# A change to a kernel

A Trainium2 kernel in raw Bass. Each change is traced through the code before it is run; then its result is given, and at the end why.

## The inputs

The reference program's inputs, by name, type and shape:

~~~text
L0_attn_x: float32 [8, 512, 128]
L0_attn_Wq: float32 [128, 128]
L0_attn_bq: float32 [128]
L0_attn_Wk: float32 [128, 128]
L0_attn_bk: float32 [128]
L0_attn_Wv: float32 [128, 128]
L0_attn_bv: float32 [128]
L0_attn_Wo: float32 [128, 128]
L0_attn_bo: float32 [128]
L0_ffn_g1: float32 [128]
L0_ffn_be1: float32 [128]
L0_ffn_mix_w: float32 [128, 128]
L0_ffn_mix_b: float32 [128]
L0_ffn_g2: float32 [128]
L0_ffn_be2: float32 [128]
L0_ffn_router_w: float32 [128, 8]
L0_ffn_w1: float32 [8, 128, 512]
L0_ffn_b1: float32 [8, 512]
L0_ffn_w2: float32 [8, 512, 128]
L0_ffn_b2: float32 [8, 128]
L0_c: float32 [8, 128]
L0_wmod: float32 [128, 768]
L1_attn_phase: float32 [4, 128]
L1_attn_Wq: float32 [128, 512]
L1_attn_bq: float32 [512]
L1_attn_Wk: float32 [128, 512]
L1_attn_bk: float32 [512]
L1_attn_Wv: float32 [128, 512]
L1_attn_bv: float32 [512]
L1_attn_Wo: float32 [512, 128]
L1_attn_bo: float32 [128]
L1_ffn_Wqkv: float32 [6, 128, 3072]
L1_ffn_q_scale: float32 [6, 64]
L1_ffn_k_scale: float32 [6, 64]
L1_ffn_Wo: float32 [6, 1024, 128]
L1_ffn_ln_g: float32 [6, 128]
L1_ffn_ln_b: float32 [6, 128]
L1_ffn_W1: float32 [6, 128, 682]
L1_ffn_b1: float32 [6, 682]
L1_ffn_W2: float32 [6, 341, 128]
L1_ffn_b2: float32 [6, 128]
L1_c: float32 [8, 128]
L1_wmod: float32 [128, 768]
~~~

## The kernel

This version passes the check below. Parts that the changes do not touch are left out, as marked.

~~~python
from contextlib import ExitStack
import numpy as np
import concourse.bass as bass
from concourse import mybir
F32 = mybir.dt.float32
BF16 = mybir.dt.bfloat16
ACT = mybir.ActivationFunctionType
ALU = mybir.AluOpType
AX_X = mybir.AxisListType.X
B, T, D = 8, 512, 128
P = 128
TT = T // P
EPS = 1e-5
BANK = 512
# ... lines 15 to 18 left out
DEPTH, H2, HD2, WIN = 6, 16, 64, 32
INNER = H2 * HD2
QK_SCALE = 8.0
DI = 341
PADW = WIN + 1
XW = PADW + T
LN_RANGE = 2.0 ** 20
def constants():
# ... lines 27 to 31 left out
    half = HD0 // 2
# ... lines 33 to 46 left out
    c["lower"] = np.broadcast_to(np.tril(np.ones((E0, E0), f), -1).reshape(1, -1), (P, E0 * E0)).copy()
    t = np.arange(P) % TB
    c["mask1"] = np.where(t[:, None] == t[None, :], 0, NEG).astype(f)
    q = (np.arange(P) % WIN)[:, None]
    k = np.arange(2 * WIN)[None, :]
    ok = (q <= k) & (q >= k - WIN)
    first = ok & ((np.arange(P)[:, None] >= 64) | (k >= WIN))
# ... lines 54 to 60 left out
    power = ((tok - T // 2) / f(WIN // 2)).astype(f)
# ... lines 62 to 77 left out
    def sb(self, ctx, name, shape, dt=F32):
        return ctx.enter_context(self.nc.sbuf_tensor(name, shape, dt))
# ... lines 80 to 83 left out
def prelude(core, A, C):
# ... lines 85 to 92 left out
    with ExitStack() as ctx:
# ... lines 94 to 102 left out
        px = core.ps(ctx, "px", [P, 4, BANK])
        pm = core.ps(ctx, "pm", [P, 2, BANK])
        pw = core.ps(ctx, "pw", [P, 2, BANK])
        names = ["L0_attn_Wq", "L0_attn_Wk", "L0_attn_Wv", "L0_attn_Wo"]
        NSMALL = 6 + 2 + 2 + 4 + 4
        with nc.Block() as block:
# ... lines 109 to 127 left out
            def _(pe):
# ... lines 129 to 141 left out
                for l in range(2):
                    for j in range(6):
                        at = (l * 6 + j) * B
                        mm = pe.matmul(pm[:, 1, at:at + B], wmod[:, l, P * j:P * j + P], sct[:, l, :],
                                       start=True, stop=True)
                mm.then_inc(mod_done, 1)
# ... lines 148 to 155 left out
            def _(act):
# ... lines 157 to 166 left out
                for n in range(B * TT // 4):
                    act.wait_ge(turned, n + 1)
                    act.activation(S.xr[:, n, :], px[:, n % 4, :], ACT.Identity).then_inc(taken, 1)
# ... lines 170 to 197 left out
def norm_stage(core, source, target, scale, shift, batches=B, shifted_from=None):
# ... lines 199 to 203 left out
    def stage(before):
        with ExitStack() as ctx:
            pc = core.ps(ctx, tag + "_pc", [P, U, BANK])
            pv = core.ps(ctx, tag + "_pv", [P, U, BANK])
# ... lines 208 to 254 left out
def attention0(core):
    nc, S = core.nc, core
    names = ("proj_done rope_step q_ready parts_step v_done v_ready rep_done rep_taken score_done max_ready maxt_done "
             "part_step rows_ready gated st_done exp_done pv_done o_ready ot_done onorm_step of_done of_ready y_done "
             "x_ready hs_ready zeroed sel_ready").split()
    sm = {n: core.sem("a0_" + n) for n in names}
# ... lines 261 to 264 left out
    KR = NP * NP * HD0
# ... lines 266 to 269 left out
    with ExitStack() as ctx:
# ... lines 271 to 288 left out
        ring = core.ps(ctx, "a0_ring", [P, 4, BANK])
        og = core.ps(ctx, "a0_og", [P, 2, BANK])
        t1 = core.ps(ctx, "a0_t1", [P, BANK])
        t2 = core.ps(ctx, "a0_t2", [P, BANK])
        with nc.Block() as block:
# ... lines 294 to 300 left out
            def _(pool):
# ... lines 302 to 306 left out
                with pool.Fori(0, B - 1) as b:
                    pool.wait_ge(sm["v_done"], b + 1)
# ... lines 309 to 321 left out
            def _(pe):
# ... lines 323 to 328 left out
                def one(b, last):
                    pe.wait_ge(sm["onorm_step"], b * 8 + 1)
                    for c in range(TT):
                        mm = pe.matmul(t1[:, P * c:P * c + P], hs[:, P * c:P * c + P], S.w0[:, 2, :], start=True, stop=True)
                    mm.then_inc(sm["v_done"], 1)
                    def stack(h):
# ... lines 335 to 339 left out
                        for x in range(2):
                            if h and x:
                                pe.wait_ge(sm["rep_taken"], (b * H0 + h) * 2)
                            for i in range(NP):
                                mm = pe.matmul(og[0:KR, x, :], sel[:, x, i, h, :], parts[:, i, x, :], start=(i == 0),
                                               stop=(i == NP - 1))
                            mm.then_inc(sm["rep_done"], 1)
                    def largest(h):
                        pe.wait_ge(sm["rep_taken"], (b * H0 + h) * 2 + 2)
                        for c in range(TT):
# ... lines 350 to 352 left out
                            pe.matmul(ring[:, n % 4, :], qs[0:KR, 0, h, P * c:P * c + P], qs[0:KR, 1, h, :], start=True,
                                      stop=True).then_inc(sm["score_done"], 1)
                    pe.wait_ge(sm["exp_done"], b * NE + 1)
                    def turn_maxima(half):
                        pe.wait_ge(sm["max_ready"], b * NE + NE // 2 * (half + 1))
                        if half == 0:
                            pe.wait_ge(sm["x_ready"], b + 1)
# ... lines 360 to 372 left out
                    def scores(n):
# ... lines 374 to 378 left out
                        pe.matmul(ring[:, n % 4, :], qs[0:KM, 1, GH * g + j, P * c:P * c + P], qs[0:KM, 0, GH * g + j, :],
# ... lines 380 to 418 left out
                    pe.matmul(t2[:, :], S.w0[:, 3, :], of[:, :], start=True, stop=True).then_inc(sm["y_done"], 1)
# ... lines 420 to 424 left out
            def _(act):
                def one(b, last):
                    def copy_out(g):
# ... lines 428 to 430 left out
                        act.activation(os_[:, g % 2, :], og[:, g % 2, :], ACT.Identity).then_inc(sm["o_ready"], 1)
                    for h in range(H0):
                        for x in range(2):
                            act.wait_ge(sm["rep_done"], (b * H0 + h) * 2 + x + 1)
                            act.activation(qs[0:KR, x, h, :], og[0:KR, x, :], ACT.Identity).then_inc(sm["rep_taken"], 1)
                    for m in range(NE):
# ... lines 437 to 440 left out
                        act.activation(pt[:, to:to + 2, :], ring[:, s:s + 2, :], ACT.Exp,
# ... lines 442 to 446 left out
                    act.activation(of[:, :], t2[:, :], ACT.Identity).then_inc(sm["of_ready"], 1)
# ... lines 448 to 453 left out
            def _(dve):
                def prepare(b):
                    for i in range(2):
                        for half, (table, out) in enumerate(((S.cos0, ta), (S.sin0, tb))):
                            dve.wait_ge(sm["proj_done"], b * 4 + 2 * i + half + 1)
                            at = 2 * half + i
                            dve.scalar_tensor_tensor(out=out[:, i, :], in0=t2[:, :], scalar=S.bq[:, at:at + 1], in1=table[:, :],
# ... lines 461 to 471 left out
                def one(b, last):
                    dve.wait_ge(sm["v_done"], b + 1)
                    dve.tensor_tensor(vv[:, :, :, 0:HD0], t1[:, :].rearrange("p (c h d) -> p c h d", c=TT, h=H0),
                                      S.bv0[:, :].rearrange("p (h d) -> p h d", h=H0).unsqueeze(1).broadcast_to([P, TT, H0, HD0]),
                                      ALU.add).then_inc(sm["v_ready"], 1)
                    def maxima(h):
                        for c in (0, 2):
                            m = h * TT + c
                            dve.wait_ge(sm["score_done"], b * NS + m + 2)
                            dve.tensor_reduce(mx[:, h // HH, c:c + 2, h % HH], ring[:, m % 4:m % 4 + 2, :], AX_X, ALU.max,
# ... lines 482 to 504 left out
                    for g in range(4):
# ... lines 506 to 510 left out
                        dve.tensor_tensor(o, t[:, :, :, 0:HD0], rc[:, :, :].unsqueeze(3).broadcast_to([P, TT, GH, HD0]),
                                          ALU.mult).then_inc(sm["onorm_step"], 1)
                    dve.wait_ge(sm["y_done"], b + 1)
# ... lines 514 to 516 left out
                    dve.tensor_tensor(S.xr[:, b, :], S.xr[:, b, :], tx[:, :], ALU.add).then_inc(sm["x_ready"], 1)
                dve.sem_inc(sm["onorm_step"], 1)
                dve.sem_inc(sm["x_ready"], 1)
                dve.memset(sel[:, :, :, :, :].rearrange("p x i h m -> p (x i h m)"), 0.0).then_inc(sm["sel_ready"], 1)
                dve.wait_ge(sm["sel_ready"], 1)
                heads = S.identb[:, :].rearrange("p (h d) -> p h d", h=H0).unsqueeze(2).broadcast_to([P, H0, NP, HD0])
# ... lines 523 to 533 left out
def mix_stage(core, A):
    nc, S = core.nc, core
    loaded, mixed, step, done = core.sem("mix_loaded"), core.sem("mix_done"), core.sem("mix_step"), core.sem("mix_added")
    with ExitStack() as ctx:
# ... lines 538 to 540 left out
        pm = core.ps(ctx, "mix_ps", [P, 4, BANK])
# ... lines 542 to 562 left out
def router_stage(core, A, comb, b1t, b2t):
# ... lines 564 to 569 left out
    with ExitStack() as ctx:
# ... lines 571 to 575 left out
        mx, sm = core.sb(ctx, "rt_max", [P, N]), core.sb(ctx, "rt_sum", [P, N])
# ... lines 577 to 580 left out
        pl = core.ps(ctx, "rt_pl", [P, BANK])
        pb = core.ps(ctx, "rt_pb", [P, BANK])
        pt = core.ps(ctx, "rt_pt", [P, 4, BANK])
        with nc.Block() as block:
# ... lines 585 to 591 left out
            def _(pe):
                pe.wait_ge(loaded, 64)
                for n in range(N):
                    b, c = n // TT, n % TT
                    mm = pe.matmul(pl[:, E0 * n:E0 * n + E0], S.xa[:, b, PADW + P * c:PADW + P * c + P], w[:, :],
                                   start=True, stop=True)
                mm.then_inc(logits, 1)
                pe.transpose(pb[:, 0:32], b1[:, :], S.ident[0:32, 0:32])
                pe.transpose(pb[:, 32:40], b2[:, :], S.ident[0:8, 0:8]).then_inc(biases, 1)
# ... lines 601 to 608 left out
            def _(act):
# ... lines 610 to 612 left out
                for b in range(B):
                    act.wait_ge(turned, b + 1)
                    act.activation(comb[:, b, :], pt[0:96, b % 4, :], ACT.Identity).then_inc(taken, 1)
# ... lines 616 to 619 left out
            def _(dve):
# ... lines 621 to 627 left out
                def wide(ap):
                    return ap[:, :].unsqueeze(2).broadcast_to([P, N, E0])
                def pairs(ap):
                    return ap[:, :, :].rearrange("p n (e o) -> p n e o", e=E0)
                def by_expert():
                    return pr[:, :, :].unsqueeze(3).broadcast_to([P, N, E0, E0])
                def by_other():
                    return pr[:, :, :].unsqueeze(2).broadcast_to([P, N, E0, E0])
# ... lines 636 to 645 left out
                ordered(dve.tensor_tensor(eq[:, :, :], eq[:, :, :], low[:, :].unsqueeze(1).broadcast_to([P, N, E0 * E0]),
# ... lines 647 to 660 left out
                dve.tensor_copy(b1t[:, :], pb[:, 0:32])
                dve.tensor_copy(b2t[:, :], pb[:, 32:40])
def experts_stage(core, comb, w1, w2, b1t, b2t):
    nc, S = core.nc, core
    FC = F0 // P
    NH = E0 * FC
    sm = {n: core.sem("ex_" + n) for n in "h_done h_ready y_done c_done c_ready y_ready acc_ready x_ready".split()}
    with ExitStack() as ctx:
# ... lines 669 to 672 left out
        ph = core.ps(ctx, "ex_ph", [P, 4, BANK])
        py = core.ps(ctx, "ex_py", [P, 2, BANK])
        pc = core.ps(ctx, "ex_pc", [P, 2, BANK])
        with nc.Block() as block:
            @block.tensor
            def _(pe):
                pe.wait_ge(S.experts_loaded, 32)
                with pe.Fori(0, B) as b:
# ... lines 681 to 689 left out
                    def down(e):
                        pe.wait_ge(sm["y_ready"], b * E0 + e + 1)
                        for f in range(FC):
                            n = e * FC + f
                            pe.wait_ge(sm["h_ready"], b * NH + n + 5)
                            mm = pe.matmul(py[:, e % 2, :], w2[:, e, f, :], hs[:, n % (2 * FC), :], start=(f == 0),
                                           stop=(f == FC - 1))
                        mm.then_inc(sm["y_done"], 1)
# ... lines 698 to 703 left out
            def _(act):
# ... lines 705 to 707 left out
                with act.Fori(0, B) as b:
                    for e in range(E0):
                        act.wait_ge(sm["y_done"], b * E0 + e + 1)
# ... lines 711 to 717 left out
                        act.activation(cs[:, e % 2, :], pc[:, e % 2, :], ACT.Identity).then_inc(sm["c_ready"], 1)
            @block.vector
            def _(dve):
                dve.sem_inc(sm["y_ready"], 2)
                dve.sem_inc(sm["y_done"], 2)
                dve.sem_inc(sm["x_ready"], 1)
                with dve.Fori(0, B) as b:
                    for e in range(E0):
                        dve.wait_ge(sm["y_done"], b * E0 + e + 3)
# ... lines 727 to 731 left out
                    dve.scalar_tensor_tensor(out=S.xr[:, b, :], in0=acc[:, :], scalar=S.mod[:, 0, 5, bass.ds(b, 1)],
                                             in1=S.xr[:, b, :], op0=ALU.mult, op1=ALU.add).then_inc(sm["x_ready"], 1)
            @block.gpsimd
            def _(pool):
                pool.sem_inc(sm["acc_ready"], 2)
                with pool.Fori(0, B) as b:
                    pool.wait_ge(sm["x_ready"], b + 1)
# ... lines 739 to 770 left out
def attention1(core, A, C):
    nc, S = core.nc, core
    sm = {n: core.sem("a1_" + n) for n in ("loaded loaded_cast trig_step trig_ready sin_done hs_ready proj_done act_ready dve_ready s_done v_done "
                                           "max_ready sub_ready exp_done sum_ready rsum_ready norm_ready t_done t_ready "
                                           "v_ready o_done o_ready y_done gated x_ready start setup").split()}
# ... lines 776 to 782 left out
    with ExitStack() as ctx:
# ... lines 784 to 788 left out
        mask = core.sb(ctx, "a1_mask", [P, P], BF16)
# ... lines 790 to 798 left out
        vs = core.sb(ctx, "a1_v", [P, 2, 4, HD1])
        pr = core.sb(ctx, "a1_p", [P, 2, 4, P])
        pn = core.sb(ctx, "a1_pn", [P, 2, 4, P])
        at = core.sb(ctx, "a1_pt", [P, 2, 4, P])
# ... lines 803 to 805 left out
        ring = core.ps(ctx, "a1_ring", [P, 4, BANK])
        ps = core.ps(ctx, "a1_s", [P, 2, BANK])
        po = core.ps(ctx, "a1_po", [P, BANK])
        py = core.ps(ctx, "a1_py", [P, BANK])
        with nc.Block() as block:
# ... lines 811 to 825 left out
            def _(pool):
                pool.dma_start(mask[:, :], C["mask1"]).then_inc(sm["loaded_cast"], 16)
                pool.wait_ge(sm["loaded_cast"], 16)
                with pool.Fori(0, B) as b:
                    pool.wait_ge(sm["v_done"], b * NG + 1)
                    pool.tensor_copy(hs[:, :], S.h[:, b, :]).then_inc(sm["hs_ready"], 1)
                    for g in range(NG):
                        pool.wait_ge(sm["rsum_ready"], b * NG + g + 1)
                        pool.wait_ge(sm["t_done"], b * NG + g + 1)
                        pool.tensor_tensor(pn[:, g % 2, :, :], pr[:, g % 2, :, :],
                                           rs[:, g % 2, :].unsqueeze(2).broadcast_to([P, 4, P]),
                                           ALU.mult).then_inc(sm["norm_ready"], 1)
            @block.tensor
            def _(pe):
                pe.wait_ge(sm["loaded"], NLOAD)
                pe.wait_ge(sm["setup"], 1)
                pe.sem_inc(sm["v_done"], 1)
                pe.sem_inc(sm["t_done"], 2)
                with pe.Fori(0, B) as b:
                    pe.wait_ge(sm["hs_ready"], b + 1)
                    for n in range(2 * H1):
# ... lines 847 to 854 left out
                        pe.matmul(ring[:, 2 * k + h % 2, :], w[:, HD1 * h:HD1 * h + HD1], hs[:, :], start=True,
                                  stop=True).then_inc(sm["proj_done"], 1)
                    def scores(g):
# ... lines 858 to 861 left out
                        pe.matmul(ps[:, g % 2, :], S.identb[:, :], mask4[:, :, :].rearrange("p n m -> p (n m)"), start=True,
                                  stop=False, skip_group_check=True)
                        for i in range(4):
                            for part in range(2):
                                mm = pe.matmul(ps[:, g % 2, P * i:P * i + P],
                                               qp[:, part, 4 * g + i, :, :].rearrange("p h t -> p (h t)"),
                                               kp[:, part, 4 * g + i, :, :].rearrange("p h t -> p (h t)"),
                                               start=False, stop=(part == 1), skip_group_check=True)
                        mm.then_inc(sm["s_done"], 1)
                        if g >= 2:
                            pe.wait_ge(sm["v_ready"], b * NG + g)
                        for h in range(H1):
                            for i in range(4):
                                at_ = TB * (4 * g + i)
                                mm = pe.matmul(ring[TB * h:TB * h + TB, g % 2, P * i:P * i + P], hs[:, at_:at_ + TB],
                                               wv[:, HD1 * h:HD1 * h + HD1], start=True, stop=True)
                        mm.then_inc(sm["v_done"], 1)
                    def turn(g):
# ... lines 880 to 882 left out
                        for i in range(4):
                            tr = pe.transpose(ring[:, 2 + g % 2, P * i:P * i + P], pn[:, g % 2, i, :], S.ident[:, :])
                        tr.then_inc(sm["t_done"], 1)
                    def weighted(g):
# ... lines 887 to 889 left out
                        for i in range(4):
                            mm = pe.matmul(po[:, P * i:P * i + P], vs[:, g % 2, i, :], at[:, g % 2, i, :], start=True, stop=True)
                        mm.then_inc(sm["o_done"], 1)
# ... lines 893 to 900 left out
                    pe.wait_ge(sm["x_ready"], b + 1)
                    for j in range(H1):
                        mm = pe.matmul(py[:, :], wo[:, j, :], ot[:, :, :].rearrange("p h (r j) -> p h r j", j=H1)[:, :, :, j],
                                       start=(j == 0), stop=(j == H1 - 1))
                    mm.then_inc(sm["y_done"], 1)
            @block.scalar
            def _(act):
# ... lines 908 to 912 left out
                with act.Fori(0, B) as b:
                    for h in range(H1):
# ... lines 915 to 917 left out
                        for part in range(2):
                            act.activation(qp[:, part, :, h, :], ring[:, h % 2, :].rearrange("p (n t) -> p n t", t=TB),
                                           ACT.Identity, bias=tbias[:, part, h:h + 1],
                                           scale=trig[:, part, h:h + 1]).then_inc(sm["act_ready"], 1)
                    for s in range(NG + 1):
# ... lines 923 to 925 left out
                        if s:
                            g = s - 1
                            act.wait_ge(sm["t_done"], b * NG + g + 3)
                            act.wait_ge(sm["o_done"], b * NG + g + 1)
                            act.activation(at[:, g % 2, :, :].rearrange("p n m -> p (n m)"), ring[:, 2 + g % 2, :],
                                           ACT.Identity).then_inc(sm["t_ready"], 1)
            @block.vector
            def _(dve):
# ... lines 934 to 936 left out
                dve.sem_inc(sm["x_ready"], 1)
                dve.sem_inc(sm["s_done"], 1)
                dve.sem_inc(sm["o_done"], 2)
                dve.sem_inc(sm["norm_ready"], 2)
                dve.sem_inc(sm["y_done"], 1)
# ... lines 942 to 965 left out
                dve.tensor_copy(mask4[:, :, :], mask[:, :].unsqueeze(1).broadcast_to([P, 4, P])).then_inc(sm["setup"], 1)
                with dve.Fori(0, B) as b:
                    for h in range(H1):
                        dve.wait_ge(sm["proj_done"], b * 2 * H1 + 2 * h + 2)
                        for part in range(2):
                            dve.tensor_scalar(kp[:, part, :, h, :], ring[:, 2 + h % 2, :].rearrange("p (n t) -> p n t", t=TB),
                                              bqk[:, 1, h:h + 1], trig[:, part, h:h + 1], ALU.add,
                                              ALU.mult).then_inc(sm["dve_ready"], 1)
                    for s in range(NG + 2):
                        if s < NG:
                            g, i = s, s % 2
                            dve.wait_ge(sm["s_done"], b * NG + g + 2)
                            S4 = ps[:, i, :].rearrange("p (n m) -> p n m", m=P)
                            dve.tensor_reduce(mx[:, i, :], S4, AX_X, ALU.max).then_inc(sm["max_ready"], 1)
                            dve.wait_ge(sm["max_ready"], b * NG + g + 1)
                            dve.wait_ge(sm["norm_ready"], b * NG + g + 1)
                            dve.tensor_tensor(pr[:, i, :, :], S4, mx[:, i, :].unsqueeze(2).broadcast_to([P, 4, P]),
                                              ALU.subtract).then_inc(sm["sub_ready"], 1)
                            dve.wait_ge(sm["v_done"], b * NG + g + 2)
                            if g >= 2:
                                dve.wait_ge(sm["o_done"], b * NG + g + 1)
                            dve.tensor_tensor(vs[:, i, :, :], ring[:, i, :].rearrange("p (n m) -> p n m", m=HD1),
                                              bv[:, :].unsqueeze(1).broadcast_to([P, 4, HD1]), ALU.add).then_inc(sm["v_ready"], 1)
                            dve.wait_ge(sm["exp_done"], b * NG + g + 1)
                            dve.tensor_reduce(su[:, i, :], pr[:, i, :, :], AX_X, ALU.add).then_inc(sm["sum_ready"], 1)
                            dve.wait_ge(sm["sum_ready"], b * NG + g + 1)
                            dve.reciprocal(rs[:, i, :], su[:, i, :]).then_inc(sm["rsum_ready"], 1)
                        if s >= 2:
                            g = s - 2
                            dve.wait_ge(sm["o_done"], b * NG + g + 3)
                            if g == 0:
                                dve.wait_ge(sm["y_done"], b + 1)
                            dve.tensor_copy(ot[:, :, P * g:P * g + P].rearrange("p h (n t) -> p n h t", t=TB),
                                            po[:, :].rearrange("p (n h t) -> p n h t", n=4, h=H1)).then_inc(sm["o_ready"], 1)
                    dve.wait_ge(sm["y_done"], b + 2)
                    dve.tensor_scalar(tx[:, :], py[:, :], bo[:, 0:1], S.mod[:, 1, 2, bass.ds(b, 1)], ALU.add,
                                      ALU.mult).then_inc(sm["gated"], 1)
                    dve.wait_ge(sm["gated"], b + 1)
                    dve.tensor_tensor(S.xr[:, b, :], S.xr[:, b, :], tx[:, :], ALU.add).then_inc(sm["x_ready"], 1)
NPAIR = H2 // 2
NT = B * TT
NW = P // WIN
# ... lines 1008 to 1014 stand in the diff
        self.xs_ready = [core.sem("la_xs%d_ready" % i) for i in range(TT)]
        sb = lambda name, shape, dt=F32: core.sb(ctx, "la_" + name, shape, dt)
        self.wqkv = sb("wqkv", [P, 3 * INNER])
        self.wo = sb("wo", [P, NPAIR, P])
        self.qks = sb("qks", [P, 2, HD2])
        self.rope = sb("rope", [P, 2, TT, 2, HD2])
        self.cs = sb("cs", [P, 2, TT, 2, HD2])
        self.maskf = sb("maskf", [P, 2, 2 * WIN], BF16)
        self.mask = sb("mask", [P, 2, NPAIR, 2 * WIN], BF16)
        self.xs = sb("xs", [P, TT, P])
        self.work = sb("work", [P, 3, 2, INNER])
        self.sq, self.t1, self.t2 = (self.work[:, i, :, :] for i in range(3))
        self.ss = sb("ss", [P, 2, H2])
        self.rn = sb("rn", [P, 2, H2])
        self.qkn = sb("qkn", [P, 2, INNER])
        self.kt = sb("kt", [P, 2, NPAIR, P + WIN])
        self.qb = sb("qb", [P, NPAIR, NW, 2 * WIN])
        self.pr = sb("pr", [P, 2, NPAIR, 2 * WIN])
# ... lines 1033 to 1040 stand in the diff
        loaded, cast, ready = S.sem("la_tables"), S.sem("la_masks"), S.sem("la_zeroed")
        with nc.Block() as block:
            @block.sync
            def _(sp):
# ... lines 1045 to 1063 stand in the diff
                          "rn_ready", "pn_ready", "turn_done"):
                    dve.sem_inc(sm[n], 4)
    def layer(self, layer, weights_count, src, dst, load_next):
        nc, S, sm = self.core.nc, self.core, self.sm
        me = self
        def G(n):
            return layer * NT + n
        def steps(eng, before, step, after):
            before()
            with eng.Fori(0, B - 1) as b:
                for i in range(TT):
                    step(b * TT + i, b, i, True, True, True, True)
            for i in range(TT):
                step((B - 1) * TT + i, B - 1, i, False, i < TT - 3, i < TT - 2, i < TT - 1)
            after()
        with ExitStack() as ctx:
            pa = S.ps(ctx, "la_pa", [P, 4, BANK])
            ring = S.ps(ctx, "la_ring", [P, 4, BANK])
            with nc.Block() as block:
                @block.tensor
                def _(pe):
                    def project(n, b, i, k):
                        if k == 0:
                            pe.wait_ge(me.xs_ready[i], 32 * (layer * B + b) + 32)
                            pe.wait_ge(sm["x_ready"], G(n) + 1)
                        pe.wait_ge(sm["sin_ready"], 2 * G(n - 1) + k + 1 + 4)
                        for half in range(2):
                            at = INNER * k + BANK * half
                            mm = pe.matmul(pa[:, 2 * k + half, :], me.xs[:, i, :], me.wqkv[:, at:at + BANK], start=True, stop=True)
                        mm.then_inc(sm["proj_done"], 1)
                    def turn(n, steady):
                        for u in range(4):
                            if u % 2 == 0:
                                pe.wait_ge(sm["qkn_ready"], 2 * G(n) + u // 2 + 1 + 2)
                            if steady:
                                if u < 2:
                                    pe.wait_ge(sm["sub_ready"], 2 * G(n - 1) + u + 1)
                                    pe.wait_ge(sm["o_taken"], 2 * (G(n) - 2) + u + 1 + 2)
                                elif u == 2:
                                    pe.wait_ge(sm["pt_taken"], 4 * (G(n) - 2) + 4 + 4)
                            for j in range(4):
                                at = (u % 2) * BANK + P * j
                                tr = pe.transpose(ring[:, u, P * j:P * j + P], me.qkn[:, u // 2, at:at + P], S.ident[:, :])
                            tr.then_inc(sm["turn_done"], 1)
                    def score(n, i, half):
                        s = i % 2
                        for u in half:
                            pe.wait_ge(sm["q_taken"], 4 * G(n) + 4)
                            pe.wait_ge(sm["k_taken"], 2 * G(n) + 2)
                            first = 1 if (i == 0 and u == 0) else 0
                            pe.matmul(ring[:, u, :], S.identb[:, :], me.mask[:, first, :, :].rearrange("p n m -> p (n m)"),
                                      start=True, stop=False, skip_group_check=True)
                            for w in (2 * u, 2 * u + 1):
                                r = 64 * (w % 2)
                                for p in range(NPAIR):
                                    mm = pe.matmul(ring[r:r + 64, u, 64 * p:64 * p + 64], me.qb[:, p, w, :],
                                                   me.kt[:, s, p, WIN * w:WIN * w + 64], start=False, stop=True,
                                                   skip_group_check=True)
                            mm.then_inc(sm["s_done"], 1)
                    def values(n, i, follows):
                        for x in range(2):
                            if follows:
                                pe.wait_ge(sm["k_taken"], 2 * G(n + 1) + 1 + x)
                            else:
                                pe.wait_ge(sm["pt_taken"], 4 * G(n - 1) + 4 + 4)
                            at = 2 * INNER + BANK * x
                            pe.matmul(ring[:, 2 + x, :], me.xs[:, i, :], me.wqkv[:, at:at + BANK], start=True,
                                      stop=True).then_inc(sm["v_done"], 1)
                    def turn_weights(n):
                        for u in range(2):
                            pe.wait_ge(sm["v_taken"], 2 * G(n) + u + 1)
                            pe.wait_ge(sm["pn_ready"], 2 * G(n) + u + 1 + 4)
                            for j in range(NPAIR // 2):
                                tr = pe.transpose(ring[:, 2 + u, P * j:P * j + P],
# ... lines 1138 to 1160 stand in the diff
                        else:
                            pe.wait_ge(sm["x_ready"], G(n) + 4)
                        for p in range(NPAIR):
                            if p % 4 == 0:
                                pe.wait_ge(sm["o_taken"], 2 * G(n) + p // 4 + 1 + 2)
                            mm = pe.matmul(pa[:, 0, 0:P], me.wo[:, p, :], me.os[:, p, :], start=(p == 0), stop=(p == NPAIR - 1))
                        mm.then_inc(sm["y_done"], 1)
                    def before():
                        pe.wait_ge(S.weights_a, weights_count)
                        for n in range(3):
                            project(n, 0, n, 0)
                            project(n, 0, n, 1)
                            if n == 1:
                                turn(0, False)
                                score(0, 0, (0, 1))
                    def step(n, b, i, more4, more3, more2, more1):
                        ahead = (n + 3, b + 1 if i + 3 >= TT else b, (i + 3) % TT)
                        if more1:
                            turn(n + 1, True)
                        if more3:
                            project(*ahead, 0)
                        values(n, i, more1)
                        if more1:
                            score(n + 1, (i + 1) % TT, (0,))
                        turn_weights(n)
                        if more1:
                            score(n + 1, (i + 1) % TT, (1,))
                        if more3:
                            project(*ahead, 1)
                        weigh(n, i, more1, more3)
                    steps(pe, before, step, lambda: None)
                @block.sync
                def _(sp):
                    def shift(b, i):
                        for half in range(2):
                            r, at = slice(64 * half, 64 * half + 64), PADW + P * i - half
                            sp.dma_start(me.xs[r, i, :], src[r, b, at:at + P]).then_inc(me.xs_ready[i], 16)
                    def before():
                        for i in range(TT):
                            shift(0, i)
                        with nc.allow_non_contiguous_dma("small vectors turned onto the partitions"):
                            load_next(sp, layer)
                    def step(n, b, i, more4, more3, more2, more1):
# ... lines 1204 to 1209 stand in the diff
                    def add_parts(n):
                        for k in range(2):
                            pool.wait_ge(sm["cos_ready"], 2 * G(n) + k + 1 + 2)
                            pool.wait_ge(sm["sin_ready"], 2 * G(n) + k + 1 + 4)
                            pool.tensor_tensor(me.t1[:, k, :], me.t1[:, k, :], me.t2[:, k, :], ALU.add).then_inc(sm["add_ready"], 1)
                    def scale(n, parts):
                        for k in parts:
                            pool.wait_ge(sm["add_ready"], 2 * G(n) + k + 1 + 2)
                            pool.wait_ge(sm["rn_ready"], 2 * G(n) + k + 1 + 4)
                            pool.wait_ge(sm["turn_done"], 4 * G(n) + 4 if k else 4 * G(n) + 2)
                            pool.tensor_tensor(me.qkn[:, k, :].rearrange("p (h d) -> p h d", h=H2),
                                               me.t1[:, k, :].rearrange("p (h d) -> p h d", h=H2),
                                               me.rn[:, k, :].unsqueeze(2).broadcast_to([P, H2, HD2]),
                                               ALU.mult).then_inc(sm["qkn_ready"], 1)
                    def normalize(n):
                        for u in range(2):
                            pool.wait_ge(sm["rsum_ready"], 2 * G(n) + u + 1)
                            pool.wait_ge(sm["pt_done"], 2 * G(n) + u - 1 + 4)
                            pool.tensor_tensor(me.pn[:, u, :, :], me.pr[:, u, :, :],
                                               me.rs[:, u, :].unsqueeze(2).broadcast_to([P, NPAIR, 2 * WIN]),
                                               ALU.mult).then_inc(sm["pn_ready"], 1)
                    def before():
                        add_parts(0)
                        scale(0, (0, 1))
                        add_parts(1)
                        scale(1, (0, 1))
                        add_parts(2)
                    def step(n, b, i, more4, more3, more2, more1):
                        if more2:
                            scale(n + 2, (0,))
                        normalize(n)
                        if more2:
                            scale(n + 2, (1,))
                        if more3:
                            add_parts(n + 3)
                    steps(pool, before, step, lambda: None)
                @block.scalar
                def _(act):
                    def squares(n, k):
                        act.wait_ge(sm["proj_done"], 2 * G(n) + k + 1 + 4)
                        act.wait_ge(sm["ssmax_ready"], 2 * G(n) + k - 1 + 4)
                        act.activation(me.sq[:, k, :], pa[:, 2 * k:2 * k + 2, :].rearrange("p a b -> p (a b)"),
                                       ACT.Square).then_inc(sm["sq_ready"], 1)
                    def inverse_norms(n, k):
                        act.wait_ge(sm["ssmax_ready"], 2 * G(n) + k + 1 + 4)
                        act.wait_ge(sm["qkn_ready"], 2 * G(n) + k - 1 + 2)
                        act.activation(me.rn[:, k, :], me.ss[:, k, :], ACT.Ln, scale=LN_RANGE).then_inc(sm["ln_step"], 1)
                        act.wait_ge(sm["ln_step"], 2 * G(n) + k + 1)
                        act.activation(me.rn[:, k, :], me.rn[:, k, :], ACT.Exp, scale=-0.5,
                                       bias=S.half_range[:, 0:1]).then_inc(sm["rn_ready"], 1)
                    def take_q(n):
                        for u in range(2):
                            act.wait_ge(sm["turn_done"], 4 * G(n) + u + 1 + 4)
                            act.wait_ge(sm["s_done"], 2 * G(n) + 4)
                            for half in range(2):
                                r = slice(64 * half, 64 * half + 64)
                                act.activation(me.qb[r, 4 * u:4 * u + 4, :, WIN * half:WIN * half + WIN],
                                               ring[r, u, :].rearrange("p (a w t) -> p a w t", a=4, w=NW),
                                               ACT.Identity).then_inc(sm["q_taken"], 1)
                    def exps(n):
                        for u in range(2):
                            act.wait_ge(sm["sub_ready"], 2 * G(n) + u + 1)
                            act.activation(me.pr[:, u, :, :], me.pr[:, u, :, :], ACT.Exp, scale=QK_SCALE).then_inc(sm["exp_ready"], 1)
                    def take_v(n, i):
# ... lines 1274 to 1281 stand in the diff
                            turned = ring[:, 2 + u, :].rearrange("p (j w h t) -> p j w h t", j=4, w=2, h=2)
# ... lines 1283 to 1289 stand in the diff
                                    moves = ((me.pb[32:64, 1, :, parity, :, 0:WIN], at, 32, 0),
                                             (me.pb[64:96, 1, :, parity, :, 0:WIN], at + 32, 32, 0),
                                             (me.pb[64:P, 1, :, parity, :, WIN:], at, 64, 1))
                                for to, row, rows, w in moves:
                                    ins = act.activation(to, turned[row:row + rows, :, w, :, :], ACT.Identity)
                                ins.then_inc(sm["pt_taken"], 1)
                    def take_weighted(n):
                        for half in range(2):
                            act.wait_ge(sm["o_done"], 2 * G(n) + half + 1 + 4)
                            act.wait_ge(sm["y_done"], G(n) + 4)
                            act.activation(me.os[:, 4 * half:4 * half + 4, :].rearrange("p a t -> p (a t)"), ring[:, half, :],
                                           ACT.Identity).then_inc(sm["o_taken"], 1)
                    def before():
                        act.preload_act_table_set("natural_log_exp_and_others")
                        for n in range(3):
                            for k in range(2):
                                squares(n, k)
                                inverse_norms(n, k)
                            if n == 1:
                                take_q(0)
                        exps(0)
                    def step(n, b, i, more4, more3, more2, more1):
                        if more1:
                            take_q(n + 1)
                        if more3:
                            squares(n + 3, 0)
                        take_v(n, i)
                        if more3:
                            inverse_norms(n + 3, 0)
                        take_turned_weights(n)
                        if more3:
                            squares(n + 3, 1)
                        if more1:
                            exps(n + 1)
                        take_weighted(n)
                        if more3:
# ... lines 1326 to 1328 left out
                def _(dve):
                    def tables():
# ... lines 1331 to 1333 left out
                        dve.tensor_tensor(cos, me.rope[:, 0, :, :, :], scales.unsqueeze(1).broadcast_to([P, TT, 2, HD2]), ALU.mult)
                        hd = HD2 // 2
                        for half in range(2):
                            to, other = slice(hd * half, hd * half + hd), slice(hd * (1 - half), hd * (1 - half) + hd)
                            ins = dve.tensor_tensor(sin[:, :, :, to], me.rope[:, 1, :, :, to],
                                                    scales[:, :, other].unsqueeze(1).broadcast_to([P, TT, 2, hd]), ALU.mult)
                        ins.then_inc(sm["table_step"], 1)
                        dve.wait_ge(sm["table_step"], layer + 1)
# ... lines 1342 to 1348 left out
                    def rope(n, i, k):
# ... lines 1350 to 1353 left out
                        dve.tensor_tensor(me.t1[:, k, :].rearrange("p (h d) -> p h d", h=H2), raw,
                                          me.cs[:, 0, i, k, :].unsqueeze(1).broadcast_to([P, H2, HD2]),
                                          ALU.mult).then_inc(sm["cos_ready"], 1)
                        t2 = me.t2[:, k, :].rearrange("p (h d) -> p h d", h=H2)
                        for half in range(2):
                            to, other = slice(hd * half, hd * half + hd), slice(hd * (1 - half), hd * (1 - half) + hd)
                            ins = dve.tensor_tensor(t2[:, :, to], raw[:, :, other],
                                                    me.cs[:, 1, i, k, to].unsqueeze(1).broadcast_to([P, H2, hd]), ALU.mult)
                        ins.then_inc(sm["sin_ready"], 1)
                    def take_k(n, i):
                        s = i % 2
                        for u in range(2):
                            dve.wait_ge(sm["turn_done"], 4 * G(n) + 2 + u + 1 + 4)
                            bank = ring[:, 2 + u, :].rearrange("p (a t) -> p a t", a=4)
                            dve.tensor_copy(me.kt[:, s, 4 * u:4 * u + 4, WIN:], bank)
                            dve.tensor_copy(me.kt[:, 1 - s, 4 * u:4 * u + 4, 0:WIN], bank[:, :, P - WIN:]).then_inc(sm["k_taken"], 1)
                    def softmax(n, u):
                        dve.wait_ge(sm["s_done"], 2 * G(n) + u + 1 + 4)
                        sc = ring[:, u, :].rearrange("p (a k) -> p a k", a=NPAIR)
# ... lines 1373 to 1375 left out
                        dve.tensor_tensor(me.pr[:, u, :, :], sc, me.mx[:, u, :].unsqueeze(2).broadcast_to([P, NPAIR, 2 * WIN]),
# ... lines 1377 to 1383 left out
                    def add_x(n, b, i):
                        dve.wait_ge(sm["y_done"], G(n) + 1 + 4)
                        at = slice(PADW + P * i, PADW + P * i + P)
                        dve.tensor_tensor(dst[:, b, at], pa[:, 0, 0:P], src[:, b, at], ALU.add).then_inc(sm["x_ready"], 1)
# ... lines 1388 to 1414 left out
def ffn_layer(core, F, layer, src, dst):
    nc, S, sm = core.nc, core, F.sm
    NC = 3
    sizes = [P, P, DI - 2 * P]
    with ExitStack() as ctx:
        pa = core.ps(ctx, "ff_pa", [P, NC, BANK])
        pg = core.ps(ctx, "ff_pg", [P, NC, BANK])
        py = core.ps(ctx, "ff_py", [P, 2, BANK])
        with nc.Block() as block:
# ... lines 1424 to 1427 left out
            def G(b):
                return layer * B + b
            @block.tensor
            def _(pe):
                def one(b, u):
# ... lines 1433 to 1439 left out
                    pe.wait_ge(sm["x_ready"], G(b) + 1)
                    for c in range(NC):
                        pe.wait_ge(sm["h_ready"], NC * G(b) + c + 4)
                        mm = pe.matmul(py[:, u, :], F.w2[0:sizes[c], c, :], F.hs[0:sizes[c], u, c, :], start=(c == 0),
                                       stop=(c == NC - 1))
                    mm.then_inc(sm["y_done"], 1)
# ... lines 1446 to 1457 left out
            def _(dve):
                def one(b, u):
                    dve.wait_ge(sm["y_done"], G(b) + 1)
# ... lines 1461 to 1466 left out
                    dve.wait_ge(sm["y_done"], G(b) + 3)
                    dve.scalar_tensor_tensor(out=dst[:, b, PADW:], in0=py[:, u, :], scalar=F.b2[:, 0:1],
                                             in1=src[:, b, PADW:], op0=ALU.add, op1=ALU.add).then_inc(sm["x_ready"], 1)
                loop(dve, one)
class FeedForward:
    def __init__(self, core, ctx, work):
        self.sm = {n: core.sem("ff_" + n) for n in "gate_done a_done gelu_ready h_ready y_done x_ready".split()}
        sb = lambda name, shape: core.sb(ctx, "ff_" + name, shape)
# ... lines 1475 to 1479 left out
def local_layers(core, A, C, upto):
# ... lines 1481 to 1483 left out
    with ExitStack() as ctx:
        L = LocalAttention(core, ctx)
        F = FeedForward(core, ctx, L.work)
# ... lines 1487 to 1505 left out
        with nc.Block() as block:
# ... lines 1507 to 1510 left out
            def _(dve):
                dve.sem_inc(S.shifted, 6 * B)
                for n, k in (("gelu_ready", 3), ("h_ready", 3), ("x_ready", 2), ("y_done", 2)):
# ... lines 1514 to 1579 left out
def store(core, out, src):
    nc, S = core.nc, core
    turned, taken, stored = core.sem("out_turned"), core.sem("out_taken"), core.sem("out_stored")
    with ExitStack() as ctx:
        px = core.ps(ctx, "out_px", [P, 4, BANK])
        xt = core.sb(ctx, "out_tokens", [P, B, T])
        with nc.Block() as block:
# ... lines 1587 to 1595 left out
            def _(act):
                for n in range(B):
                    act.wait_ge(turned, n + 1)
                    act.activation(xt[:, n, :], px[:, n % 4, :], ACT.Identity).then_inc(taken, 1)
# ... lines 1600 to 1629 left out
~~~

## The check

Each version is built for the chip and then run in the instruction-level simulator with its race detector on. The run must end, and the outputs must be finite and agree with the reference within bounds. A version can fail by a data race, a semaphore race, a deadlock, NaN or inf, wrong values, a read of memory that it has not written, or a refusal by the build. The simulator fills memory that was never written with NaN and refuses most reads of bytes that still belong to an earlier tile.

## Change 1, to the kernel above

~~~diff
--- before.py
+++ after.py
@@ -1008,7 +1008,7 @@
 class LocalAttention:
     NAMES = ("proj_done sq_ready ss_ready ssmax_ready ln_step rn_ready cos_ready sin_ready add_ready qkn_ready "
              "turn_done q_taken k_taken s_done max_ready sub_ready exp_ready sum_ready rsum_ready pn_ready "
-             "v_done v_taken pt_done pt_taken o_done o_taken y_done x_ready table_step table_ready").split()
+             "v_done v_taken tail_ready pt_done pt_taken o_done o_taken y_done x_ready table_step table_ready").split()
     def __init__(self, core, ctx):
         self.core = core
         self.sm = {n: core.sem("la_" + n) for n in self.NAMES}
@@ -1033,8 +1033,8 @@
         self.pn = sb("pn", [P, 2, NPAIR, 2 * WIN])
         self.mx, self.su, self.rs = (sb(n, [P, 2, NPAIR]) for n in ("max", "sum", "rsum"))
         self.pb = sb("pb", [P, 2, NPAIR // 2, 2, 2, 2 * WIN])
-        self.pf = sb("pf", [P, NPAIR // 2, 2, 2, WIN])
         self.vs = sb("vs", [P, 2, 2, BANK])
+        self.vf = sb("vf", [P, 2, BANK])
         self.os = sb("os", [P, NPAIR, P])
     def setup(self, A, C):
         nc, S, sm = self.core.nc, self.core, self.sm
@@ -1045,19 +1045,21 @@
                 for i, n in enumerate(("cos2", "sin2")):
                     sp.dma_start(self.rope[:, i, :, :, :].rearrange("p t k d -> p (t k d)"), C[n]).then_inc(loaded, 16)
                 sp.wait_ge(loaded, 32)
+                sp.wait_ge(ready, 1)
+                sp.dma_start(self.vf[96:P, :, :], self.vs[96:P, 1, :, :]).then_inc(sm["tail_ready"], 16)
             @block.gpsimd
             def _(pool):
                 pool.dma_start(self.maskf[:, :, :].rearrange("p n m -> p (n m)"), C["mask2"]).then_inc(cast, 16)
                 pool.memset(self.qb[:, :, :, :].rearrange("p a b c -> p (a b c)"), 0.0)
                 pool.memset(self.pb[:, :, :, :, :, :].rearrange("p a b c d e -> p (a b c d e)"), 0.0)
-                pool.memset(self.pf[:, :, :, :, :].rearrange("p b c d e -> p (b c d e)"), 0.0)
-                pool.memset(self.vs[:, :, :, :].rearrange("p a b c -> p (a b c)"), 0.0)
+                pool.memset(self.vf[:, :, :].rearrange("p a b -> p (a b)"), 0.0)
+                pool.memset(self.vs[:, :, :, :].rearrange("p a b c -> p (a b c)"), 0.0).then_inc(ready, 1)
                 pool.memset(self.kt[:, 0, :, 0:WIN], 0.0)
                 pool.wait_ge(cast, 16)
             @block.vector
             def _(dve):
                 dve.wait_ge(cast, 16)
-                dve.tensor_copy(self.mask[:, :, :, :], self.maskf[:, :, :].unsqueeze(2).broadcast_to([P, 2, NPAIR, 2 * WIN])).then_inc(ready, 1)
+                dve.tensor_copy(self.mask[:, :, :, :], self.maskf[:, :, :].unsqueeze(2).broadcast_to([P, 2, NPAIR, 2 * WIN]))
                 for n in ("qkn_ready", "cos_ready", "o_taken", "add_ready"):
                     dve.sem_inc(sm[n], 2)
                 for n in ("proj_done", "s_done", "pt_done", "o_done", "y_done", "pt_taken", "x_ready", "sin_ready", "ssmax_ready",
@@ -1138,23 +1140,20 @@
                                                   me.pn[:, u, 2 * j:2 * j + 2, :].rearrange("p a k -> p (a k)"), S.ident[:, :])
                             tr.then_inc(sm["pt_done"], 1)
                     def weigh(n, i, follows, more3):
-                        s = i % 2
+                        pe.wait_ge(sm["tail_ready"], 16 * G(n) + 16)
                         for half in range(2):
                             if follows:
                                 pe.wait_ge(sm["sub_ready"], 2 * G(n + 1) + half + 1)
                             for u in range(2):
+                                v = me.vs[:, i % 2, :, :] if u else me.vf[:, :, :]
                                 pe.wait_ge(sm["pt_taken"], 4 * G(n) + 2 * u + 2 + 4)
                                 for h in range(2):
                                     for p in range(4 * half, 4 * half + 4):
                                         at, a = 64 * (2 * (p % 4) + h), P * (p % 4)
                                         o = ring[64 * h:64 * h + 64, half, :]
-                                        mm = pe.matmul(o[:, a + 64 * u:a + 64 * u + 64], me.vs[:, s, half, at:at + 64],
-                                                       me.pb[:, u, p // 2, p % 2, h, :], start=True, stop=(u == 1),
+                                        mm = pe.matmul(o[:, a + 64 * u:a + 64 * u + 64], v[:, half, at:at + 64],
+                                                       me.pb[:, u, p // 2, p % 2, h, :], start=True, stop=True,
                                                        skip_group_check=True)
-                                        if u == 0:
-                                            pe.matmul(o[:, a:a + WIN], me.vs[:, 1 - s, half, at:at + 64],
-                                                      me.pf[:, p // 2, p % 2, h, :], start=False, stop=True,
-                                                      skip_group_check=True)
                             mm.then_inc(sm["o_done"], 1)
                         if more3:
                             pe.wait_ge(sm["sin_ready"], 2 * G(n + 3) + 1 + 4)
@@ -1204,6 +1203,8 @@
                         if more4:
                             sp.wait_ge(sm["v_done"], 2 * G(n) + 2)
                             shift(b + 1, i)
+                        sp.wait_ge(sm["o_done"], 2 * G(n) + 2 + 4)
+                        sp.dma_start(me.vf[96:P, :, :], me.vs[96:P, i % 2, :, :]).then_inc(sm["tail_ready"], 16)
                     steps(sp, before, step, lambda: None)
                 @block.gpsimd
                 def _(pool):
@@ -1274,8 +1275,8 @@
                         for x in range(2):
                             act.wait_ge(sm["v_done"], 2 * G(n) + x + 1)
                             act.wait_ge(sm["o_done"], 2 * G(n) + 4)
-                            act.activation(me.vs[:, i % 2, x, :], ring[:, 2 + x, :],
-                                           ACT.Identity).then_inc(sm["v_taken"], 1)
+                            act.activation(me.vs[:, i % 2, x, :], ring[:, 2 + x, :], ACT.Identity)
+                            act.activation(me.vf[0:64, x, :], ring[0:64, 2 + x, :], ACT.Identity).then_inc(sm["v_taken"], 1)
                     def take_turned_weights(n):
                         for u in range(2):
                             act.wait_ge(sm["pt_done"], 2 * G(n) + u + 1 + 4)
@@ -1283,7 +1284,7 @@
                             for parity in range(2):
                                 at = 64 * parity
                                 if u == 0:
-                                    moves = ((me.pf[96:P, :, parity, :, :], at, 32, 0),
+                                    moves = ((me.pb[96:P, 0, :, parity, :, 0:WIN], at, 32, 0),
                                              (me.pb[0:32, 0, :, parity, :, 0:WIN], at + 32, 32, 0),
                                              (me.pb[0:64, 0, :, parity, :, WIN:], at, 64, 1))
                                 else:
~~~

### Trace

1. Hunks in order.
 - NAMES gains `tail_ready`.
 - Buffer `pf` goes; `vf` [P, 2, BANK] F32 comes.
 - Setup: the Pool memset of `pf` becomes one of `vf`. The `vs` memset now raises `ready`; the DVE mask copy no longer does. sp waits `ready` and starts a DMA `vs[96:P, 1]` to `vf[96:P]`.
 - `weigh`: a wait on `tail_ready`; the operand is `vf` for u=0 and `vs[i%2]` for u=1; the accumulating `pf` matmul goes.
 - sp `step`: a wait on `o_done`, then a DMA of `vs[96:P, i%2]` to `vf[96:P]`.
 - `take_v`: a second copy into `vf[0:64, x]`; `v_taken` moves to it.
 - `take_turned_weights`: the window-0 previous keys go to `pb[96:P, 0, ..., 0:WIN]`.

2. Does one 128-row contraction equal the old two matmuls? Window 0 of a tile needs keys from tokens 96..127 of the previous tile and 0..31 of this one; window 1 needs 0..63. The moves for u=0 fill `pb[0:32,...,0:WIN]`, `pb[0:64,...,WIN:]` and now `pb[96:P,...,0:WIN]`. Rows 32:64 of the first 32 columns, rows 64:96, and rows 96:P of columns WIN: stay at the setup memset of 0.0. `vf` holds this tile's rows 0..63, zeros in 64:96, and the previous tail in 96:P. Every product is therefore either wanted or zero times finite, so the sum is the same.

3. Do the shapes of the new move agree? The target is [32, 4, 2, 32] (j, h, t after `parity` is fixed). The source `turned[row:row+32, :, 0, :, :]` is [32, 4, 2, 32], with row 0 or 64. The output starts at partition 96 for 32 rows, as the `pf[96:P]` move did. For `vf[0:64, x, :]`, source and target are both [64, 512] from partition 0. The DMA moves [32, 2, 512] F32 to the same shape, without a cast or transpose, so the sync queue may carry it.

4. PSUM flags. Each output block `o[:, a+64u : a+64u+64]` with a = 0, 128, 256, 384 now gets exactly one matmul with `start=True, stop=True`. The Trainium skill's PSUM page says a first matmul clears the written bits of its bank and quadrants but not the data. Nothing later in `weigh` accumulates in the bank, and a later `score` opens it with its own `start=True` matmul, so the clears lose nothing.

5. Setup order. Can the sp DMA read `vs` or overwrite `vf` too early? sp waits `ready` at 1, and only the Pool `vs` memset raises it now, since the DVE increment is gone; the wait has one possible source. The GPSIMD page warns that cores are not held together between instructions. Each core nevertheless finishes its share of `vf` before its share of `vs`, and the `vs` increment needs all eight. The `vf` memset is thus behind the increment too. No other printed line of `setup` waited on `ready`, so nothing starves.

6. `tail_ready` values. Setup leaves 16. With layer 0, n=0: `weigh` waits 16*0+16 = 16, met by setup. sp step 0 raises it to 32; `weigh(1)` waits 32. Middle n=17: waits 288 = setup plus the 17 DMAs of steps 0..16. Last n=31: waits 512. Step 31 makes 528, and layer 1 with G=32 waits 528. The count agrees in every layer.

7. Which tail is it? Step n copies `vs[96:P, i%2]`, tile n, for tile n+1. The old code read `vs[:, 1-s]`, again tile n. At i=0 the preceding tile has i=3, buffer 1, and at the start of everything buffer 1 is zeros. At i=0 the `first` mask applies, as before, over window 0's previous keys. The values match.

8. Is the one semaphore shared by two DMAs in flight? The DMA page warns that an early completion of the later transfer can satisfy a wait meant for the earlier. Step n+1's DMA is issued after `o_done` reaches 2*G(n+1)+6, which is the end of `weigh(n+1)`, and that began only after DMA n's full count. At most one is outstanding.

9. Writes to `vf` against PE reads. The tail DMA of step n follows `o_done` 2*G(n)+2+4: four seeds, two per earlier tile and both halves of n. For n=0 that is 6. The head copy in `take_v(n)` waits `o_done` 2*G(n)+4, all of n-1. The PE reads `vf` in `weigh(n)` after `turn_weights(n)` has waited `v_taken` at 2*G(n)+1 and +2. The head copies and the tail DMA touch different partitions, 0:64 and 96:P, so they need no mutual order.

10. Overwrite of `vs` while the DMA reads it? DMA n reads buffer i%2; `take_v(n+2)` rewrites it. That call waits `o_done` 2*G(n+2)+4, the end of `weigh(n+1)`, which waited `tail_ready` 16*G(n+1)+16, the completion of DMA n. The chain closes, also over a layer edge: the layer's last DMA reads buffer 1, next rewritten at n=1 after `weigh(0)`. For the setup DMA, `take_v(1)` waits behind `weigh(0)` likewise.

11. `v_taken` now sits on the second of two ACT copies. Does it cover the `vs` write? The TensorE page calls ACT's queue strict FIFO, and the second copy does not read what the first wrote. The increment comes after both reads of ring bank 2+x, which the transposes then overwrite, so that protection is kept.

12. `pb[96:P, 0]` is rewritten in step n after `take_v(n)` on the same engine, hence after `weigh(n-1)` ended. The PE reads it after `pt_taken` 4*G(n)+2+4, raised on the last of each parity's three moves; the new move comes first in that tuple.

13. Deadlock? sp now blocks in step n until `weigh(n)` ends. Its next shift, in step n+1, feeds tile n+5, which PE projects in step n+2, before `weigh(n+2)`. That shift needs only `v_done(n+1)` and `o_done(n)`, both earlier on PE. `weigh(n+1)` needs the DMA behind `o_done(n)`. No cycle appears. `load_next` is left out, and its waits cannot be seen; it runs before step 0.

14. The very last tail DMA has no waiter. Its bytes are `vs` and `vf`, and a later tile laid over them could conflict. After it come the rest of the last layer and FFN blocks, where F borrows `L.work`, not `vs` or `vf`. Later, `store` allocates 16 KiB, but addresses are unseen. If tiles stack from the same base, those bytes meet `wqkv` (12288) and `wo` (4096), not `vf`. This stays a small risk.

15. Space: `pf` was 4*2*2*32*4 = 2048 bytes, `vf` is 4096; growth is 2 KiB a partition. The total cannot be formed.

16. Weighing: no fault was followed to a failure. The riskiest new access is the tail DMA's write of `vf[96:P]`, closed by `sp.wait_ge(sm["o_done"], 2 * G(n) + 2 + 4)` on one side and `pe.wait_ge(sm["tail_ready"], 16 * G(n) + 16)` on the other. The remaining doubts are the unwaited last DMA and the unseen space. The forecast is a pass.

Verdict before the run: it passes the check (chance of passing: 82 in 100).

### Result

The version passed the check.

## Why change 1 passed

A near version read memory that it had not written, or went out of bounds:

~~~text
RuntimeError: Attempt to read data for sbuf tensor la_vs (id: 129) accessed memory that's potentially conflicting with
  - a0_probs (line 79, 
~~~

From that version to this one:

~~~diff
--- before.py
+++ after.py
@@ -1060,5 +1060,5 @@
             def _(dve):
                 dve.wait_ge(cast, 16)
-                dve.tensor_copy(self.mask[:, :, :, :], self.maskf[:, :, :].unsqueeze(2).broadcast_to([P, 2, NPAIR, 2 * WIN])).then_inc(ready, 1)
+                dve.tensor_copy(self.mask[:, :, :, :], self.maskf[:, :, :].unsqueeze(2).broadcast_to([P, 2, NPAIR, 2 * WIN]))
                 for n in ("qkn_ready", "cos_ready", "o_taken", "add_ready"):
                     dve.sem_inc(sm[n], 2)
~~~

The easiest place to break was the new setup DMA, `sp.dma_start(self.vf[96:P, :, :], self.vs[96:P, 1, :, :])`, which reads `vs` on the sync queue while Pool fills it. `sp.wait_ge(ready, 1)` guards it, and that wait is only as good as the set of increments that can meet it. In the passing version the only printed increment of `ready` in setup stands on the Pool `vs` memset, which comes after the `vf` memset, so the DMA finds both filled.

The near version differs in one line: the DVE mask copy also carried `.then_inc(ready, 1)`. The copy waits only for `cast`, so it could raise `ready` to 1 before the `vs` memset was done. The message fits: a read of `la_vs` met bytes still belonging to `a0_probs`, an earlier tensor. The message names the tensor and not the instruction; the setup DMA is the only printed instruction that waits on `ready`, so it is the reader that the differing line lets run early.

The rule comes from the code: a wait for 1 on a semaphore with two producers proves only that one has finished.

In the steady loop, `o_done` before each tail DMA and `tail_ready` before each `weigh` keep `vf[96:P]` ordered both ways.

On a chip. No chip run of this version is shown, and a pass in the simulator leaves that open.

The trace in hindsight. The forecast was right. Step 5 decided it: "the wait has one possible source" is the difference from the near version.

Step 10 holds in "next rewritten at n=1 after `weigh(0)`". Its own rule is `take_v(n+2)`, and the layer's last DMA, n=31, reads buffer 1; the next layer's n=1 does rewrite it, and `weigh(0)` there waits for 16*32+16 = 528, which that DMA completes. So the words hold.

Recounted: `tail_ready` 16, 32, 288, 512, 528 agree; `o_done` for n=0 is 6; `vf` takes 4096 bytes against 2048 for `pf`.

Steps 14 and 15 left the last DMA and the space open, on unseen addresses. The pass settles both for the build and the simulator only. Step 13 left `load_next` unseen.

To carry over. When a DMA on another queue begins to read a buffer that a setup memset fills, list every increment of the semaphore it waits on: a wait for 1 must be reachable only through that memset.
